# A change to a kernel

A Trainium2 kernel in raw Bass. Each change is traced through the code before it is run; then its result is given, and at the end why.

## The inputs

The reference program's inputs, by name, type and shape:

~~~text
L0_attn_x: float32 [4, 1024, 128]
L0_attn_log_A_diag: float32 [128, 16]
L0_attn_B_w: float32 [16, 128]
L0_attn_C_w: float32 [128, 16]
L0_attn_D_vec: float32 [128]
L0_ffn_ln1_w: float32 [128]
L0_ffn_ln1_b: float32 [128]
L0_ffn_ln2_w: float32 [128]
L0_ffn_ln2_b: float32 [128]
L0_ffn_conv_w: float32 [128, 1, 3]
L0_ffn_attn_w: float32 [128, 384]
L0_ffn_proj_w: float32 [128, 128]
L0_ffn_router_w: float32 [128, 4]
L0_ffn_expert_wv: float32 [4, 128, 1024]
L0_ffn_expert_proj: float32 [4, 512, 128]
~~~

## The kernel

This version passes the check below. Parts that the changes do not touch are left out, as marked.

~~~python
from contextlib import ExitStack
import numpy as np
import concourse.bass as bass
from concourse import mybir
F32 = mybir.dt.float32
BF16 = mybir.dt.bfloat16
U32 = mybir.dt.uint32
ALU = mybir.AluOpType
ACT = mybir.ActivationFunctionType
AX_X = mybir.AxisListType.X
P = 128
NB = 4
T = 1024
D = 128
S = 16
CH = 8
G = D * S // P
NH = 16
HD = 8
HG = 4
KT = T // P
NE = 4
DFF = 512
FT = DFF // P
EPS = 1e-5
TILES = NB * KT + NE
REGION = NB * T + P
ROWS = NE * REGION + NE * P
DI = D + 1
WE = 2 * DFF + FT * D
MASKED = -1e30
ONE_PAIR = float(np.array([0x3F803F80], np.uint32).view(np.float32)[0])
RATE_MAX = 1e4
SCALE = float(1.0 / np.sqrt(np.float32(HD)))
VC = 9
VW = 32
C_IDENT, C_MASKQ, C_MASKK = 0, P, 2 * P
C_COS, C_SIN = 3 * P, 3 * P + T
C_DS = C_SIN + T
C_DD = C_DS + S
C_PU = C_DD + 8
C_PI = C_PU + 1
C_CM = C_PI + CH
C_ONE = C_CM + CH
C_LOW = C_ONE + P
C_K = C_LOW + P
C_TI = C_K + NB * KT
C_ER = C_TI + TILES
C_P = C_ER + NE
C_ID = C_P + 1
C_IDZ = C_ID + NB * CH
C_ALL = C_IDZ + 2 * NE
# ... lines 53 to 81 left out
    def __init__(self, eng, sem):
        self.eng, self.sem, self.base, self.n = eng, sem, 0, 0
    def done(self, ins):
        ins.then_inc(self.sem, 1)
        self.n += 1
    def sync(self):
        self.eng.wait_ge(self.sem, self.base + self.n)
    def link(self, ins):
        self.done(ins)
        self.sync()
def max_units():
    out = []
    for t in range(KT):
        for chunk in range(2 if t >= 4 else 1):
            n = min(P * (t + 1) - 512 * chunk, 512)
            k = 4 if n == 128 else 2 if n == 256 else 1
            out += [(t, 512 * chunk, n, tuple(range(h, h + k)), chunk) for h in range(0, 4, k)]
    return out
def exp_units():
    out = []
    for half in range(2):
        for j in range(4 * (half + 1)):
            q0 = max(P * j, 512 * half)
            n = 512 * (half + 1) - q0
            k = 4 if n <= 256 else 2
            out += [(half, j, q0, n, tuple(range(h, h + k))) for h in range(0, 4, k)]
    return out
MAXU = max_units()
EXPU = exp_units()
def place(n, heads, i):
    at = heads.index(i)
    per = 4 if n == 128 else 2 if n == 256 else 1
    return at // per, (at % per) * n
def layer_kernel(nc, const, x, log_a, b_w, c_w, d_vec, ln1_w, ln1_b, ln2_w, ln2_b, conv_w,
                 attn_w, proj_w, router_w, expert_wv, expert_proj, out):
    ctx = ExitStack()
    with ctx:
        def sb(name, shape, dt=F32):
            return ctx.enter_context(nc.sbuf_tensor(name, shape, dt))
        def sem(name):
            return ctx.enter_context(nc.semaphore(name))
        cst = sb("cst", [P, C_COS])
        small = sb("small", [P, C_ALL - C_DS])
        def con(at, n):
            return small[:, at - C_DS:at - C_DS + n]
# ... lines 127 to 134 left out
        vecs = sb("vecs", [P, 8])
        x1 = sb("x1", [P, NB, CH, D])
        v_all = sb("v_all", [P, NB, KT, NH, VC])
        o_all = sb("o_all", [P, NB, KT, D])
# ... lines 139 to 143 left out
            def __init__(self):
                self.at = region
            def __call__(self, name, shape, dt=F32):
                size = int(np.prod(shape[1:])) * (2 if dt == BF16 else 4)
                t = nc.alloc_sbuf_tensor_at(name, shape, dt, offset=self.at)
                self.at += -(-size // 64) * 64
                assert self.at <= nc.sbuf_usable_end, (name, self.at)
                return t
# ... lines 152 to 206 left out
        turned_c = [rc(f"turned_c{u}", [P, T]) for u in range(2)]
        x2 = [rc(f"x2{u}", [P, CH, D]) for u in range(2)]
        zz = [rc(f"zz{u}", [P, CH, DI]) for u in range(2)]
        stc = [rc(f"stc{u}", [P, CH, 6]) for u in range(2)]
# ... lines 211 to 242 left out
        y_id = [rc(f"y_id{k}", [P, 1], U32) for k in range(4)]
        yg = rc("yg", [P, NB, CH, D])
        assert rc.at <= rb.at - 4 * NE * WE
        ps = ctx.enter_context(nc.psum_tensor("ps", [P, 8, 512], F32))
        def banks(a, n):
            return ps[:, a:a + n, :].rearrange("p a c -> p (a c)")
        q_parts = nc.dram_tensor("q_parts", (NB, NH, 3, HD, T), BF16, kind="Internal").ap()
        k_parts = nc.dram_tensor("k_parts", (NB, NH, 3, HD, T), BF16, kind="Internal").ap()
        h_sorted = nc.dram_tensor("h_sorted", (ROWS, DI), F32, kind="Internal").ap()
        y_rows = nc.dram_tensor("y_rows", (NB * T + 2 * NE * P, D), F32, kind="Internal").ap()
# ... lines 253 to 256 left out
        s_experts = sem("experts_loaded")
# ... lines 258 to 286 left out
        s_cast3 = [sem(f"part3_ready{k}") for k in range(2)]
        s_stored = [sem(f"parts_stored{k}") for k in range(2)]
        s_dve = sem("dve_step")
        s_pool = sem("pool_step")
# ... lines 291 to 311 left out
        s_x2 = sem("x2_ready")
        s_acc = sem("x1_x2_summed")
        s_varc = sem("variance2_ready")
        s_sdc = sem("deviation2_ready")
# ... lines 316 to 323 left out
        s_sdf = [sem(f"deviation3_ready{u}") for u in range(2)]
        s_scat = [sem(f"tokens_scattered{u}") for u in range(2)]
        s_plan = sem("tiles_planned")
        s_tail = sem("tails_cleared")
        s_zrow = sem("zeros_ready")
        s_ysc = sem("expert_out_released")
        s_id = sem("token_numbers_kept")
        s_aT = sem("activations_transposed")
        s_aTc = sem("activations_turned")
        s_zero = sem("spare_rows_cleared")
        s_hrow = [sem(f"tokens_loaded{k}") for k in range(4)]
        s_tT = sem("tokens_transposed")
        s_hTt = sem("tokens_turned")
        s_gv = sem("gate_value_ready")
        s_sg = sem("gate_silu_ready")
        s_av = sem("activations_ready")
        s_yy = sem("expert_out_ready")
        s_yr = sem("expert_out_copied")
        s_yst = [sem(f"expert_out_stored{k}") for k in range(4)]
        s_yg = [sem(f"expert_out_loaded{u}") for u in range(2)]
        s_fin = [sem(f"sum_ready{u}") for u in range(2)]
        s_res = [sem(f"result_ready{u}") for u in range(2)]
        s_out = [sem(f"result_stored{u}") for u in range(2)]
        block = ctx.enter_context(nc.Block())
        VC_CREDIT = ROPE_CREDIT = CAST3_CREDIT = 1
        STORED_CREDIT = 16
        MR_CREDIT, EX_CREDIT, PV_CREDIT, OC_CREDIT, OT_CREDIT = 2, 2, 4, 1, 2
        OUT_CREDIT, RES_CREDIT = 16, 1
        NMU, NEU = len(MAXU), len(EXPU)
        STAGE = 16 * 13
        MROW = 16 * 3
        HALF0 = sum(1 for e in EXPU if e[0] == 0)
        AT_O = (0, 6, 20, 43)
        AT_P = (3, 17, 31, 44)
        AT_Z = (10, 24, 38, 45)
        AT_L = (13, 27, 41, 46)
        AT_R = (15, 29, 42, 47)
        AT_END = 52
        def tile_turn(k, slot):
            if isinstance(k, int):
                return 16 * (k // 4 + 1)
            return 4 * (k - slot) + 16
        @block.sync
        def _(sp):
            for dst, src in (
                (cst[:, :], const[:, 0:C_COS]), (small[:, :], const[:, C_DS:C_ALL]),
                (lg_d[:, :], log_a), (cw_d[:, :], c_w),
                (lg_g[:, :], log_a.rearrange("(g e) s -> g (e s)", e=8)),
                (cw_g[:, :], c_w.rearrange("(g e) s -> g (e s)", e=8)),
                (bw_s[:, :], b_w), (d_one[:, :], d_vec.rearrange("(o d) -> o d", o=1).broadcast_to([P, D])),
            ):
                sp.dma_start(dst, src).then_inc(s_params, 16)
            for u in range(2):
                sp.dma_start(xt[u][:, :, :], x_v[u]).then_inc(s_x[u], 16)
            for dst, src in (
                (w_qkv[:, :], attn_w), (cos[:, :], const[:, C_COS:C_COS + T]),
                (sin[:, :], const[:, C_SIN:C_SIN + T]),
                (w_proj[:, :], proj_w), (w_router[:, :], router_w),
                (vecs[:, 0:1], ln1_w.rearrange("(d o) -> d o", o=1)),
                (vecs[:, 1:2], ln1_b.rearrange("(d o) -> d o", o=1)),
                (vecs[:, 2:3], ln2_w.rearrange("(d o) -> d o", o=1)),
                (vecs[:, 3:4], ln2_b.rearrange("(d o) -> d o", o=1)),
                (vecs[:, 4:7], conv_w.rearrange("c o k -> c (o k)")),
            ):
                sp.dma_start(dst, src).then_inc(s_weights, 16)
            for u in range(2):
                sp.wait_ge(s_y[u], 1)
                sp.dma_start(xt[u][:, :, :], x_v[2 + u]).then_inc(s_x[u], 16)
            with sp.Fori(0, 2) as i:
                for u in range(2):
                    for j, s, credit in ((0, s_cast1, 0), (1, s_cast2, 0), (2, s_cast3, CAST3_CREDIT)):
                        for k, dram in ((0, q_parts), (1, k_parts)):
                            sp.wait_ge(s[k], 2 * i + u + 1 + credit)
                            dst = dram[2 * i + u].rearrange("h j d t -> j h d t")[j]
                            sp.dma_start(dst, part[k][j][:, :]
                                         ).then_inc(s_stored[k], 16)
            for k in range(2):
                sp.wait_ge(s_stored[k], 16 * 3 * NB + STORED_CREDIT)
            def stage(b, g):
                q_g = q_parts[b].rearrange("h j d t -> (j d) h t")[:, 4 * g:4 * g + 4, :]
                k_g = k_parts[b].rearrange("h j d t -> (j d) h t")[:, 4 * g:4 * g + 4, :]
                for i in range(3):
                    sp.dma_start(qs[g][24 * i:24 * i + 24, :, :], q_g).then_inc(s_stage[g], 16)
                    for j in range(3):
                        at = 24 * i + 8 * j
                        sp.dma_start(ks[g][at:at + 8, :, :], k_g[8 * i:8 * i + 8]).then_inc(s_stage[g], 16)
                sp.dma_start(qs[g][96:99, :, :], zero3[:, :].unsqueeze(1).broadcast_to([3, 4, T])
                             ).then_inc(s_stage[g], 16)
            def max_rows(n, g):
                sp.wait_ge(s_mp, n + 1)
                for j in range(3):
                    sp.dma_start(qs[g][96 + j:97 + j, :, :], m_part[j][:, :]).then_inc(s_mrow, 16)
            for g in range(HG):
                sp.wait_ge(s_clear, g + 1)
                stage(0, g)
                if g == 1:
                    for u in range(2):
                        sp.wait_ge(s_vc[u], 2 + VC_CREDIT)
                    for e in range(NE):
                        sp.dma_start(w_exp[:, e, 0:2 * DFF], expert_wv[e]).then_inc(s_experts, 16)
                        sp.dma_start(w_exp[:, e, 2 * DFF:WE].rearrange("p (f d) -> p f d", d=D),
                                     expert_proj[e].rearrange("(f p) d -> p f d", p=P)
                                     ).then_inc(s_experts, 16)
            for g in range(HG):
                if g >= 1:
                    max_rows(g - 1, g - 1)
                if g >= 2:
                    sp.wait_ge(s_es, NEU * (g - 1))
                    stage(1, g - 2)
            with sp.Fori(1, NB - 1) as b:
                for g in range(HG):
                    max_rows(4 * b + g - 1, (g + 3) % 4)
                    sp.wait_ge(s_es, NEU * (4 * b + g - 1))
                    stage(b + 1 if g >= 2 else b, (g + 2) % 4)
            for g in range(HG):
                n = 4 * (NB - 1) + g
                max_rows(n - 1, (g + 3) % 4)
                if g < 2:
                    sp.wait_ge(s_es, NEU * (n - 1))
                    stage(NB - 1, g + 2)
            max_rows(4 * NB - 1, 3)
            sp.wait_ge(s_zrow, 1)
            sp.dma_start(h_sorted[NE * REGION:ROWS, :].rearrange("(e p) d -> p e d", p=P),
                         zrow[:, NE:2 * NE, :]).then_inc(s_zero, 16)
            sp.wait_ge(s_zero, 16)
            sp.wait_ge(s_plan, 1)
            for u in range(2):
                sp.wait_ge(s_scat[u], 16 * 2 * CH)
            sp.wait_ge(s_tail, 16 * NE)
            def load_tile(k, slot, wait=True):
                if wait:
                    sp.wait_ge(s_tT, k - 3)
                    sp.wait_ge(s_id, k - 3)
                row = sp.value_load(tile_row[0:1, bass.ds(k, 1)], min_val=0, max_val=ROWS - P)
                sp.dma_start(h_row[slot][:, :], h_sorted[bass.ds(row, P), :]).then_inc(s_hrow[slot], 16)
            for k in range(4):
                load_tile(k, k, wait=False)
            with sp.Fori(1, TILES // 4) as m:
                for j in range(4):
                    load_tile(4 * m + j, j)
            for k in range(4):
                sp.wait_ge(s_yst[k], tile_turn(TILES - 4 + k, k))
            for i in range(2):
                for u in range(2):
                    b = 2 * i + u
                    if i > 0:
                        sp.wait_ge(s_yg[u], 16 * i)
                    sp.dma_start(yg[:, b, :, :], y_rows[b * T:(b + 1) * T, :].rearrange("(p r) d -> p r d", r=CH)
                                 ).then_inc(s_yg[u], 16)
            with sp.Fori(0, 2) as i:
                for u in range(2):
                    sp.wait_ge(s_res[u], i + 1 + RES_CREDIT)
                    sp.dma_start(out_v[2 * i + u], zz[u][:, :, 0:D]).then_inc(s_out[u], 16)
            for u in range(2):
                sp.wait_ge(s_out[u], 32 + OUT_CREDIT)
        @block.tensor
        def _(pe):
            mm = nc.tensor.matmul
            def tp(out_, in_, k=P):
                return nc.tensor.transpose(out_, in_, ident[0:k, 0:k])
# ... lines 484 to 498 left out
            pe.wait_ge(s_weights, 16 * 10)
            with pe.Fori(0, 2) as i:
                for u in range(2):
                    pe.wait_ge(s_x[u], 16 * i + 16)
# ... lines 503 to 535 left out
                def turn_hz(u):
                    pe.wait_ge(s_hz[u], i + 1)
                    for r in range(CH):
                        last = tp(ps[:, 4 * u + 2 + r // 4, (r % 4) * P:(r % 4 + 1) * P], hz[u][:, r, :])
                    last.then_inc(s_hzt[u], 1)
                def project_qk(u, k):
                    if k == 0:
                        pe.wait_ge(s_hc[u], i + 1)
                    else:
                        pe.wait_ge(s_rope[u], 2 * i + 1 + ROPE_CREDIT)
                    for w, at in ((w_qkv, 0), (w_rot, 2)):
                        for h in range(2):
                            last = mm(ps[:, 4 * u + at + h, :], w[:, k * D:(k + 1) * D],
                                      hc[u][:, 512 * h:512 * h + 512], start=True, stop=True)
                    last.then_inc(s_qk[u], 1)
# ... lines 551 to 565 left out
            MISC, OBANK, MBANK = 5, 4, 6
# ... lines 567 to 602 left out
            def weigh(n, par, idx):
                half, j, q0, nq, heads = EXPU[idx]
                if idx == 0:
                    pe.wait_ge(s_vst, n + 1)
                if j == 0 and heads[0] == 0:
                    pe.wait_ge(s_oc, 2 * n + half + OC_CREDIT)
                pe.wait_ge(s_ex, NEU * n + idx + 1 + EX_CREDIT)
                for a, h in enumerate(heads):
                    last = mm(ps[VW * h:VW * h + VW, OBANK, q0 - 512 * half:512],
                              vs[par][:, j, h, :], pT[idx % 4][:, a * nq:(a + 1) * nq],
                              start=(j == 0), stop=(j == 4 * half + 3), skip_group_check=True)
                last.then_inc(s_pv, 1)
            def turn_max(n, par):
                pe.wait_ge(s_mg, n + 1)
                tp(ps[0:32, MISC, 0:P], mx[par][:, :, :].rearrange("p h t -> p (h t)")).then_inc(s_mt, 1)
            def turn_out(n, half):
                pe.wait_ge(s_oc, 2 * n + half + 1 + OC_CREDIT)
                for t in range(4):
                    last = tp(ps[:, MISC, t * P:(t + 1) * P], oT[half][:, t * P:(t + 1) * P])
                last.then_inc(s_ot, 1)
            def beside(at):
                for b in range(NB):
                    if at == AT_O[b]:
                        turn_o(b)
                    if at == AT_P[b]:
                        project(b)
                    if at == AT_Z[b]:
                        turn_normal(b)
                    if at == AT_L[b]:
                        logits(b)
                    if at == AT_R[b]:
                        count_before(b)
            def turn_o(b):
                pe.wait_ge(s_on, 2 * 4 * (b + 1))
                if b == 0:
                    pe.wait_ge(s_mr, NMU * 4 * NB + MR_CREDIT)
                elif b < NB - 1:
                    pe.wait_ge(s_x2, b)
                else:
                    pe.wait_ge(s_dest, b)
                for t in range(KT):
                    last = tp(ps[:, 6 + t // 4, (t % 4) * P:(t % 4 + 1) * P], o_all[:, b, t, :])
                last.then_inc(s_otr, 1)
            def project(b):
                pe.wait_ge(s_oca, b + 1)
                if b > 0:
                    pe.wait_ge(s_dest, b)
                oc = turned_c[b % 2][:, :].rearrange("c (p r) -> c p r", r=CH)
                for r in range(CH):
                    last = mm(ps[:, 6 + r // 4, (r % 4) * P:(r % 4 + 1) * P], oc[:, :, r], w_proj[:, :],
                              start=(r % 4 == 0), stop=True, skip_group_check=True)
                last.then_inc(s_pj, 1)
            def turn_normal(b):
                pe.wait_ge(s_zz, b + 1)
                if b < 2:
                    pe.wait_ge(s_oca, b + 2)
                for r in range(CH):
                    last = tp(ps[:, 6 + r // 4, (r % 4) * P:(r % 4 + 1) * P], zz[b % 2][:, r, 0:D])
                last.then_inc(s_zt, 1)
            def logits(b):
                pe.wait_ge(s_h2, b + 1)
                for r in range(CH):
                    last = mm(ps[:, 6, r * NE:(r + 1) * NE], turned_c[b % 2][:, r * P:(r + 1) * P],
                              w_router[:, :], start=(r == 0), stop=True, skip_group_check=True)
                last.then_inc(s_lg, 1)
            def count_before(b):
                pe.wait_ge(s_rc, b + 1)
                mm(ps[:, 7, 0:NE], con(C_LOW, P), rowc[:, :], start=True, stop=True, skip_group_check=True)
                mm(ps[:, 7, NE:2 * NE], con(C_ONE, P), rowc[:, :], start=False, stop=True,
                   skip_group_check=True).then_inc(s_rp, 1)
            def step(mn, mb, mg, en, eg, first_exp=False, last_exp=False, at=None):
                done_m = 0
                def maxima(upto):
                    nonlocal done_m
                    while mn is not None and done_m < min(upto, NMU):
                        max_unit(mn, mb, mg, done_m)
                        done_m += 1
# ... lines 680 to 714 left out
            step(3, 0, 3, 1, 1)
            with pe.Fori(1, NB) as b:
                for g in range(HG):
                    step(4 * b + g, b, g, 4 * b + g - 2, (g + 2) % 4)
# ... lines 719 to 721 left out
            turn_out(4 * NB - 1, 1)
            for at in range(2 * NEU, AT_END):
                beside(at)
            pe.wait_ge(s_experts, 16 * 2 * NE)
            pe.wait_ge(s_on, 2 * 4 * NB)
            pe.wait_ge(s_dest, NB)
            HBANK, YBANK = 6, 7
            def expert(k):
                return pe.value_load(tile_expert[0:1, bass.ds(k, 1)], min_val=0, max_val=NE - 1)
            def turn_tile(k, s4):
                pe.wait_ge(s_hrow[s4], tile_turn(k, s4))
                if not isinstance(k, int) or k > 0:
                    pe.wait_ge(s_hTt, k)
                tp(ps[:, HBANK, 0:P], h_row[s4][:, 0:D]).then_inc(s_tT, 1)
            def up(k, s2, first=False):
                e = expert(k)
                pe.wait_ge(s_hTt, k + 1)
                if not first:
                    pe.wait_ge(s_av, k - 1)
                for v in range(2):
                    mm(ps[:, 2 * s2 + v, :], hT_t[s2][:, :], w_exp[:, e, v * DFF:(v + 1) * DFF],
                       start=True, stop=True).then_inc(s_gv, 1)
            def turn_activations(k, s2, first=False):
                pe.wait_ge(s_av, k + 1)
                if not first:
                    pe.wait_ge(s_aTc, k - 1)
                for f in range(FT):
                    last = tp(ps[:, 4 + s2, f * P:(f + 1) * P], act_v[s2][:, f * P:(f + 1) * P])
                last.then_inc(s_aT, 1)
            def down(k, s2, first=False):
                e = expert(k)
                pe.wait_ge(s_aTc, k + 1)
                if not first:
                    pe.wait_ge(s_yr, k)
                for f in range(FT):
                    at = 2 * DFF + f * D
                    last = mm(ps[:, YBANK, 0:D], act_T[s2][:, f, :], w_exp[:, e, at:at + D],
                              start=(f == 0), stop=(f == FT - 1))
                last.then_inc(s_yy, 1)
            def work(k, j, start=4):
                up(k, j % 2, first=(start < 2))
                if start > 0:
                    turn_activations(k - 1, (j + 1) % 2, first=(start < 3))
                turn_tile(k + 1, (j + 1) % 4)
                if start > 1:
                    down(k - 2, j % 2, first=(start < 3))
            turn_tile(0, 0)
            for k in range(4):
                work(k, k, k)
            with pe.Fori(1, TILES // 4 - 1) as m:
                for j in range(4):
                    work(4 * m + j, j)
            for j in range(3):
                work(TILES - 4 + j, j)
            up(TILES - 1, 1)
            turn_activations(TILES - 2, 0)
            down(TILES - 3, 1)
            turn_activations(TILES - 1, 1)
            down(TILES - 2, 0)
            down(TILES - 1, 1)
        @block.scalar
        def _(act):
            A = nc.scalar.activation
            for u in range(2):
                act.sem_inc(s_stored[u], STORED_CREDIT)
            act.sem_inc(s_pv, PV_CREDIT)
            act.sem_inc(s_ot, OT_CREDIT)
            act.wait_ge(s_params, 16 * 8)
            A(lg_d[:, :], lg_d[:, :], ACT.Exp)
            A(lg_g[:, :], lg_g[:, :], ACT.Exp).then_inc(s_set_act, 1)
            act.wait_ge(s_set_dve, 2)
            A(pu[:, :], aT[:, :], ACT.Exp, scale=small[:, C_PU - C_DS:C_PU - C_DS + 1])
            for r in range(CH):
                at = C_PI - C_DS + r
                A(pi[:, r, :], aT[:, :], ACT.Exp, scale=small[:, at:at + 1])
                last = A(ph[:, r, :], aG[:, :], ACT.Exp, scale=-float(r + 1))
            last.then_inc(s_set_act, 1)
            act.wait_ge(s_weights, 16 * 10)
            act.wait_ge(s_set_dve, 3)
            with act.Fori(0, 2) as i:
                for u in range(2):
                    act.wait_ge(s_xtr[u], i + 1)
# ... lines 804 to 817 left out
                for u in range(2):
                    m = 2 * i + u
                    for k in range(2):
                        act.wait_ge(s_sum[k], m + 1)
                        act.wait_ge(s_stored[k], 48 * m + STORED_CREDIT)
                        A(part[k][0][:, :], tq[k][:, :], ACT.Copy).then_inc(s_cast1[k], 1)
                    for k in range(2):
# ... lines 825 to 832 left out
            def negate_max(n, first=False):
                act.wait_ge(s_mt, n + 1)
                if not first:
                    act.wait_ge(s_mp, n)
                A(m_neg[:, :], ps[0:32, 5, 0:P], ACT.Copy, scale=-1.0).then_inc(s_mn, 1)
            def copy_out(n, half):
                units = HALF0 if half == 0 else NEU
                act.wait_ge(s_pv, NEU * n + units + PV_CREDIT)
                act.wait_ge(s_ot, 2 * n + half - 1 + OT_CREDIT)
                A(oT[half][:, :], ps[:, 4, :], ACT.Copy).then_inc(s_oc, 1)
            def beside(at):
                for b in range(NB):
                    if at == AT_O[b] + 1:
                        if b == 0:
                            act.wait_ge(s_es, NEU * (4 * NB - 2))
# ... lines 848 to 850 left out
                        A(turned_c[b % 2][:, :], banks(6, 2), ACT.Copy).then_inc(s_oca, 1)
                    if at == AT_P[b] + 4:
                        act.wait_ge(s_varc, b + 1)
                        A(scc[b % 2][:, 0, :], mvc[b % 2][:, :, 1], ACT.Sqrt, bias=eps_t[:, 0:1]).then_inc(s_sdc, 1)
                    if at == AT_Z[b] + 1 + 3 * (b == 3):
                        act.wait_ge(s_zt, b + 1)
                        A(turned_c[b % 2][:, :], banks(6, 2), ACT.Identity, scale=vecs[:, 2:3],
# ... lines 858 to 875 left out
                    if k == 8 and max_n is not None:
                        negate_max(max_n)
                copy_out(n, 1)
            negate_max(0, first=True)
            exps(0, 1)
            exps(1, 2)
            with act.Fori(1, NB) as b:
                for g in range(HG):
                    exps(4 * b + g - 2, 4 * b + g - 1)
            exps(4 * NB - 2, 4 * NB - 1, at=0)
            exps(4 * NB - 1, None, at=NEU)
            for at in range(2 * NEU, AT_END):
                beside(at)
            def turned(k, s2, first=False):
                act.wait_ge(s_tT, k + 1)
                if not first:
                    act.wait_ge(s_gv, 2 * (k - 1))
                A(hT_t[s2][:, :], ps[:, 6, 0:P], ACT.Identity, scale=vecs[:, 2:3], bias=vecs[:, 3:4]
                  ).then_inc(s_hTt, 1)
            def silu(k, s2, first=False):
                act.wait_ge(s_gv, 2 * k + 1)
                if not first:
                    act.wait_ge(s_av, k - 1)
                A(gate[s2][:, :], ps[:, 2 * s2, :], ACT.Silu).then_inc(s_sg, 1)
            def activations_turned(k, s2, first=False):
                act.wait_ge(s_aT, k + 1)
                if not first:
                    act.wait_ge(s_yy, k - 1)
                A(act_T[s2][:, :, :].rearrange("p f t -> p (f t)"), ps[:, 4 + s2, :], ACT.Copy
                  ).then_inc(s_aTc, 1)
            def work(k, j, start=4):
                silu(k, j % 2, first=(start < 2))
                if start > 0:
                    activations_turned(k - 1, (j + 1) % 2, first=(start < 3))
                turned(k + 1, (j + 1) % 2, first=(start < 1))
            turned(0, 0, first=True)
            for k in range(4):
                work(k, k, k)
            with act.Fori(1, TILES // 4 - 1) as m:
                for j in range(4):
                    work(4 * m + j, j)
            for j in range(3):
                work(TILES - 4 + j, j)
            silu(TILES - 1, 1)
            activations_turned(TILES - 2, 0)
            activations_turned(TILES - 1, 1)
            with act.Fori(0, 2) as i:
                for u in range(2):
                    act.wait_ge(s_varf[u], i + 1)
                    A(scc[u][:, 0, :], mvc[u][:, :, 1], ACT.Sqrt, bias=eps_t[:, 0:1]).then_inc(s_sdf[u], 1)
        @block.vector
        def _(dve):
            V = nc.vector
            chain = Chain(dve, s_dve)
            for u in range(2):
                dve.sem_inc(s_cast3[u], CAST3_CREDIT)
            def merge_halves(to, stats, tmp):
                m0, m1, v0, v1 = (stats[:, :, c] for c in (1, 4, 2, 5))
                V.tensor_tensor(tmp[:, 0, :], m0, m1, ALU.add)
                V.tensor_tensor(tmp[:, 1, :], m0, m1, ALU.subtract)
                chain.link(V.tensor_tensor(tmp[:, 2, :], v0, v1, ALU.add))
                V.tensor_scalar(to[:, :, 0], tmp[:, 0, :], 0.5, None, ALU.mult)
                chain.link(V.scalar_tensor_tensor(out=tmp[:, 3, :], in0=tmp[:, 1, :], scalar=0.25,
                                                  in1=tmp[:, 1, :], op0=ALU.mult, op1=ALU.mult))
                return V.scalar_tensor_tensor(out=to[:, :, 1], in0=tmp[:, 2, :], scalar=1.0 / D,
                                              in1=tmp[:, 3, :], op0=ALU.mult, op1=ALU.add)
            V.memset(eps_t[:, :], EPS)
            V.memset(b_pad[:, :], 0.0)
# ... lines 944 to 949 left out
            V.tensor_copy(mask_k[:, :], cst[:, C_MASKK:C_MASKK + P])
            V.tensor_scalar(d_one[:, :], d_one[:, :], 1.0, None, ALU.add)
            V.tensor_copy(c_rep[:, :, :], cw_d[:, :].unsqueeze(1).broadcast_to([P, CH, S]))
            dve.wait_ge(s_set_act, 1)
# ... lines 954 to 981 left out
            A_CHAIN = 16
            base = chain.n
            with dve.Fori(0, 2) as i:
                chain.base, chain.n = base + A_CHAIN * i, 0
                for u in range(2):
# ... lines 987 to 992 left out
                for u in range(2):
                    dve.wait_ge(s_u[u], i + 1)
                    chain.link(V.tensor_tensor_scan(hs[u][:, 1:G * P + 1], decay[:, :, :].rearrange("p g c -> p (g c)"),
                                                    banks(4 * u, 4), 0.0, ALU.mult, ALU.add))
                    V.memset(hs[u][:, 0:G * P].rearrange("p (g c) -> p g c", c=P)[:, :, 0:1], 0.0
                             ).then_inc(s_scan[u], 1)
                for u in range(2):
# ... lines 1000 to 1011 left out
                    for r in range(CH):
                        V.tensor_scalar(x1[:, 2 * i + u, r, :].rearrange("p (g e) -> p g e", e=8), y[:, r, :, :],
                                        mv[u][:, r, 0:1], sc[u][:, 1, r:r + 1], ALU.subtract, ALU.mult)
                    dve.wait_ge(s_sd[u], 2 * i + 2)
                    V.reciprocal(sc[u][:, 5, :], sc[u][:, 4, :]).then_inc(s_x1[u], 1)
                def convolve(u):
                    dve.wait_ge(s_hT[u], i + 1)
                    for k in range(3):
                        if k == 0:
                            ins = V.tensor_scalar(hc[u][:, :], hT[u][:, 0:T], vecs[:, 4:5], None, ALU.mult)
                        else:
                            ins = V.scalar_tensor_tensor(out=hc[u][:, :], in0=hT[u][:, k:T + k],
                                                         scalar=vecs[:, 4 + k:5 + k], in1=hc[u][:, :],
                                                         op0=ALU.mult, op1=ALU.add)
                        if k < 2:
                            chain.link(ins)
                        else:
                            ins.then_inc(s_hc[u], 1)
                def turn(u, k):
                    dve.wait_ge(s_qk[u], 2 * i + k + 1)
                    dve.wait_ge(s_cast3[k], 2 * i + u + CAST3_CREDIT)
                    V.tensor_tensor(tq[k][:, :], banks(4 * u, 2), cos[:, :], ALU.mult)
                    V.tensor_tensor(tr[k][:, :], banks(4 * u + 2, 2), sin[:, :], ALU.mult
                                    ).then_inc(s_rope[u], 1)
                    dve.wait_ge(s_rope[u], 2 * i + k + 1 + ROPE_CREDIT)
                    V.tensor_tensor(tq[k][:, :], tq[k][:, :], tr[k][:, :], ALU.add).then_inc(s_sum[k], 1)
                convolve(0)
                turn(0, 0)
# ... lines 1040 to 1050 left out
            def reduce_unit(n, par, idx):
                t, k0, nk, heads, chunk = MAXU[idx]
                dve.wait_ge(s_ms, NMU * n + idx + 1)
                m = len(heads)
                dst = mx[par][:, heads[0]:heads[0] + m, t] if chunk == 0 else \
                    mxb[par][:, heads[0]:heads[0] + m, t - 4]
                V.tensor_reduce(dst, ps[:, 6 + idx % 2, 0:m * nk].rearrange("p (h k) -> p h k", h=m),
                                AX_X, ALU.max).then_inc(s_mr, 1)
            def combine(n, par):
                dve.wait_ge(s_mr, NMU * (n + 1) + MR_CREDIT)
                V.tensor_tensor(mx[par][:, :, 4:8], mx[par][:, :, 4:8], mxb[par][:, :, :], ALU.max
                                ).then_inc(s_mg, 1)
            def normalise(n, b, eg, half):
                dve.wait_ge(s_ot, 2 * n + half + 1 + OT_CREDIT)
                o = ps[:, 5, :].rearrange("p (t h d) -> p t h d", t=4, h=4)
                chain.link(V.reciprocal(rden[half][:, :, :], o[:, :, :, HD]))
                dst = o_all[:, b, 4 * half:4 * half + 4, 32 * eg:32 * eg + 32].rearrange(
                    "p t (h d) -> p t h d", d=HD)
                V.tensor_tensor(dst, o[:, :, :, 0:HD], rden[half][:, :, :].unsqueeze(3).broadcast_to([P, 4, 4, HD]),
                                ALU.mult).then_inc(s_on, 1)
# ... lines 1071 to 1088 left out
            B_CHAIN = 8
            base = chain.base + chain.n
            with dve.Fori(1, NB) as b:
                chain.base, chain.n = base + B_CHAIN * (b - 1), 0
                for g in range(HG):
# ... lines 1094 to 1097 left out
            def moments(u, signal):
                for r in range(CH):
                    last = V.bn_stats(stc[u][:, r, :], x2[u][:, r, :])
                chain.link(last)
                merge_halves(mvc[u], stc[u], hvc[u]).then_inc(signal, 1)
            def normal(u, signal):
                chain.link(V.reciprocal(scc[u][:, 1, :], scc[u][:, 0, :]))
                for r in range(CH):
                    last = V.tensor_scalar(zz[u][:, r, 0:D], x2[u][:, r, :], mvc[u][:, r, 0:1],
                                           scc[u][:, 1, r:r + 1], ALU.subtract, ALU.mult)
                last.then_inc(signal, 1)
            def add_and_normalise(b):
# ... lines 1110 to 1114 left out
                if b > 1:
                    dve.wait_ge(s_acc, b - 1)
                V.tensor_tensor(x2[u][:, :, :], x1[:, b, :, :],
                                banks(6, 2).rearrange("p (r d) -> p r d", d=D), ALU.add).then_inc(s_x2, 1)
                dve.wait_ge(s_x2, b + 1)
                moments(u, s_varc)
# ... lines 1121 to 1127 left out
            def pick_experts(b):
# ... lines 1129 to 1131 left out
                chain.link(V.tensor_tensor(pick[:, :, :], lg, lmax[:, :].unsqueeze(2).broadcast_to([P, CH, NE]),
                                           ALU.is_ge))
                chain.link(V.tensor_scalar(left[:, :], pick[:, :, 0], -1.0, 1.0, ALU.mult, ALU.add))
                for e in range(1, NE):
                    chain.link(V.tensor_tensor(pick[:, :, e], pick[:, :, e], left[:, :], ALU.mult))
                    if e < NE - 1:
                        chain.link(V.tensor_tensor(left[:, :], left[:, :], pick[:, :, e], ALU.subtract))
                V.tensor_reduce(rowc[:, :], pick[:, :, :].rearrange("p r e -> p e r"), AX_X, ALU.add
                                ).then_inc(s_rc, 1)
                for e in range(NE):
                    last = V.tensor_tensor_scan(incl[:, :, e], pick[:, :, e], zero8[:, :], 0.0, ALU.add, ALU.add)
                chain.link(last)
            def choose_rows(b):
                dve.wait_ge(s_rp, b + 1)
                chain.link(V.tensor_tensor(offs[:, :], ps[:, 7, 0:NE], count[:, :], ALU.add))
                V.tensor_tensor(count[:, :], ps[:, 7, NE:2 * NE], count[:, :], ALU.add)
                chain.link(V.tensor_tensor(offs[:, :], offs[:, :], con(C_ER, NE), ALU.add))
                chain.link(V.tensor_tensor(incl[:, :, :], incl[:, :, :],
                                           offs[:, :].unsqueeze(1).broadcast_to([P, CH, NE]), ALU.add))
                chain.link(V.tensor_tensor(incl[:, :, :], incl[:, :, :], pick[:, :, :], ALU.mult))
                chain.link(V.tensor_reduce(rank[:, :], incl[:, :, :], AX_X, ALU.add))
                V.tensor_copy(dest[:, b, :], rank[:, :]).then_inc(s_dest, 1)
            for at in range(AT_END):
                n = 4 * NB - 2 + at // NEU
                if at in (2, NEU + 2, 2 * NEU):
# ... lines 1157 to 1159 left out
                for b in range(NB):
                    if at == AT_P[b]:
                        add_and_normalise(b)
                    if at == AT_L[b]:
                        pick_experts(b)
                    if at == AT_R[b]:
                        choose_rows(b)
            chain.link(V.memset(zrow[:, :, :], 0.0))
            V.tensor_copy(zrow[:, :, D:DI].bitcast(U32), con(C_IDZ, 2 * NE).unsqueeze(2)).then_inc(s_zrow, 1)
            V.tensor_tensor(above[:, :, :], count[:, :].unsqueeze(2).broadcast_to([P, NE, NB * KT]),
                            con(C_K, NB * KT).unsqueeze(1).broadcast_to([P, NE, NB * KT]), ALU.is_gt)
            chain.link(V.tensor_scalar(offs[:, :], count[:, :], con(C_P, 1), None, ALU.add))
            V.tensor_reduce(tiles_e[:, :], above[:, :, :], AX_X, ALU.add)
            chain.link(V.tensor_tensor(last_row[:, :], offs[:, :], con(C_ER, NE), ALU.add))
            chain.link(V.tensor_scalar(tail[:, :], last_row[:, :], 1.0, None, ALU.add))
            chain.link(V.tensor_copy(cum_e[:, :], tiles_e[:, :]))
            for e in range(1, NE):
                chain.link(V.tensor_tensor(cum_e[:, e:e + 1], cum_e[:, e:e + 1], cum_e[:, e - 1:e], ALU.add))
            V.tensor_scalar(jump_e[:, :], tiles_e[:, :], -float(P), float(REGION), ALU.mult, ALU.add)
            chain.link(V.tensor_tensor(past[:, :, :], con(C_TI, TILES).unsqueeze(2).broadcast_to([P, TILES, NE]),
                                       cum_e[:, :].unsqueeze(1).broadcast_to([P, TILES, NE]), ALU.is_ge))
            chain.link(V.tensor_tensor(past_j[:, :, :], past[:, :, :],
                                       jump_e[:, :].unsqueeze(1).broadcast_to([P, TILES, NE]), ALU.mult))
            V.tensor_reduce(tile_f[:, 0, :], past[:, :, :], AX_X, ALU.add)
            chain.link(V.tensor_reduce(tile_f[:, 1, :], past_j[:, :, :], AX_X, ALU.add))
            V.tensor_scalar(tile_expert[:, :], tile_f[:, 0, :], float(NE - 1), None, ALU.min)
            V.scalar_tensor_tensor(out=tile_row[:, :], in0=con(C_TI, TILES), scalar=float(P), in1=tile_f[:, 1, :],
                                   op0=ALU.mult, op1=ALU.add).then_inc(s_plan, 1)
            def weigh_values(k, s2, first=False):
                dve.wait_ge(s_gv, 2 * k + 2)
                dve.wait_ge(s_sg, k + 1)
                if not first:
                    dve.wait_ge(s_aT, k - 1)
                V.tensor_tensor(act_v[s2][:, :], ps[:, 2 * s2 + 1, :], gate[s2][:, :], ALU.mult
                                ).then_inc(s_av, 1)
            def keep_numbers(k, s4, first=False):
                dve.wait_ge(s_hrow[s4], tile_turn(k, s4))
                if not first:
                    dve.wait_ge(s_yst[s4], tile_turn(k, s4) - 16)
                V.tensor_copy(y_id[s4][:, :], h_row[s4][:, D:DI].bitcast(U32)).then_inc(s_id, 1)
            def copy_y(k, s4, first=False):
                dve.wait_ge(s_yy, k + 1)
                if not first:
                    dve.wait_ge(s_yst[s4], tile_turn(k, s4) - 16)
                V.tensor_copy(y_row[s4][:, :], ps[:, 7, 0:D]).then_inc(s_yr, 1)
            for k in range(8):
                weigh_values(k, k % 2, first=(k < 2))
                keep_numbers(k, k % 4, first=(k < 4))
                if k > 1:
                    copy_y(k - 2, (k - 2) % 4, first=(k - 2 < 4))
            with dve.Fori(2, TILES // 4) as m:
                for j in range(4):
                    weigh_values(4 * m + j, j % 2)
                    keep_numbers(4 * m + j, j)
                    copy_y(4 * m + j - 2, (j + 2) % 4)
            copy_y(TILES - 2, 2)
            copy_y(TILES - 1, 3)
            dve.wait_ge(s_acc, NB)
            F_CHAIN = 8
            base = chain.base + chain.n
            with dve.Fori(0, 2) as i:
                chain.base, chain.n = base + F_CHAIN * i, 0
                for u in range(2):
                    dve.wait_ge(s_yg[u], 16 * (i + 1))
                    dve.wait_ge(s_res[u], i + RES_CREDIT)
                    V.tensor_tensor(x2[u][:, :, :], yg[:, 2 * i + u, :, :], x1[:, 2 * i + u, :, :], ALU.add
                                    ).then_inc(s_fin[u], 1)
                for u in range(2):
                    dve.wait_ge(s_fin[u], i + 1)
                    moments(u, s_varf[u])
                for u in range(2):
                    dve.wait_ge(s_out[u], 16 * i + OUT_CREDIT)
                    dve.wait_ge(s_sdf[u], i + 1)
                    dve.wait_ge(s_varf[u], i + 1)
                    normal(u, s_res[u])
                assert chain.n == F_CHAIN, chain.n
        @block.gpsimd
        def _(pool):
            G_ = nc.gpsimd
            for u in range(2):
                pool.sem_inc(s_out[u], OUT_CREDIT)
                pool.sem_inc(s_res[u], RES_CREDIT)
            G_.memset(ones[:, :], 1.0).then_inc(s_pool, 1)
            G_.memset(v_all[:, :, :, :, :].rearrange("p b t h c -> p (b t h c)"), 1.0).then_inc(s_pool, 1)
            pool.wait_ge(s_weights, 16 * 10)
            for k in range(2):
                w = w_qkv[:, k * D:(k + 1) * D].rearrange("c (h a d) -> c h a d", a=2, d=HD // 2)
                r = w_rot[:, k * D:(k + 1) * D].rearrange("c (h a d) -> c h a d", a=2, d=HD // 2)
                G_.tensor_copy(r[:, :, 0, :], w[:, :, 1, :])
                G_.tensor_copy(r[:, :, 1, :], w[:, :, 0, :])
            pool.wait_ge(s_set_act, 2)
            G_.tensor_copy(decay[:, :, :], ph[:, CH - 1, :].unsqueeze(2).broadcast_to([P, G, P])
                           ).then_inc(s_pool, 1)
            pool.wait_ge(s_pool, 3)
            G_.memset(decay[:, :, 0:1], 0.0).then_inc(s_set_pool, 1)
            with pool.Fori(0, 2) as i:
                for u in range(2):
                    pool.wait_ge(s_xtr[u], i + 1)
                    G_.tensor_tensor(xt[u][:, :, :], xt[u][:, :, :], d_one[:, :].unsqueeze(1).broadcast_to([P, CH, D]),
                                     ALU.mult).then_inc(s_xd[u], 1)
                for u in range(2):
                    pool.wait_ge(s_x1[u], i + 1)
                    G_.tensor_tensor(hz[u][:, :, :], x1[:, 2 * i + u, :, :],
                                     sc[u][:, 5, :].unsqueeze(2).broadcast_to([P, CH, D]), ALU.mult
                                     ).then_inc(s_hz[u], 1)
                for u in range(2):
                    m = 2 * i + u
                    for k in range(2):
                        pool.wait_ge(s_sum[k], m + 1)
                        pool.wait_ge(s_cast1[k], m + 1)
                        G_.tensor_tensor(tr[k][:, :], tq[k][:, :], part[k][0][:, :], ALU.subtract
                                         ).then_inc(s_rest1[k], 1)
                    for k in range(2):
                        pool.wait_ge(s_rest1[k], m + 1)
                        pool.wait_ge(s_cast2[k], m + 1)
                        G_.tensor_tensor(part[k][2][:, :], tr[k][:, :], part[k][1][:, :], ALU.subtract
                                         ).then_inc(s_cast3[k], 1)
            for u in range(2):
                pool.wait_ge(s_stored[u], 16 * 3 * NB + STORED_CREDIT)
                pool.wait_ge(s_vc[u], 2 + VC_CREDIT)
            for n in range(2):
                G_.memset(vs[n][:, :, :, :].rearrange("p t h c -> p (t h c)"), 0.0).then_inc(s_vclear, 1)
            def values(n, b, g):
                pool.wait_ge(s_vclear, 2)
                G_.tensor_copy(vs[g % 2][:, :, :, 0:VC], v_all[:, b, :, 4 * g:4 * g + 4, :]
                               ).then_inc(s_vst, 1)
            def max_parts(n, first=False):
                pool.wait_ge(s_mn, n + 1)
                if not first:
                    pool.wait_ge(s_mrow, MROW * n)
                G_.tensor_tensor(m_part[0][:, :], m_neg[:, :], ones[:, :], ALU.mult).then_inc(s_mpc, 1)
                pool.wait_ge(s_mpc, 3 * n + 1)
                G_.tensor_tensor(m_res[:, :], m_neg[:, :], m_part[0][:, :], ALU.subtract).then_inc(s_mpc, 1)
                pool.wait_ge(s_mpc, 3 * n + 2)
                G_.tensor_tensor(m_part[1][:, :], m_res[:, :], ones[:, :], ALU.mult).then_inc(s_mpc, 1)
                pool.wait_ge(s_mpc, 3 * n + 3)
                G_.tensor_tensor(m_part[2][:, :], m_res[:, :], m_part[1][:, :], ALU.subtract).then_inc(s_mp, 1)
            values(0, 0, 0)
            values(1, 0, 1)
            for g in range(HG):
# ... lines 1300 to 1302 left out
                max_parts(g, first=(g == 0))
            with pool.Fori(1, NB) as b:
                for g in range(HG):
                    n = 4 * b + g
                    pool.wait_ge(s_pv, NEU * (n - 1) + PV_CREDIT)
                    values(n, b, g)
                    max_parts(n)
            for b in range(NB):
                if b > 0:
                    pool.wait_ge(s_x2, b)
                    G_.tensor_tensor(x1[:, b - 1, :, :], x1[:, b - 1, :, :], x2[(b - 1) % 2][:, :, :], ALU.add
                                     ).then_inc(s_acc, 1)
                pool.wait_ge(s_dest, b + 1)
                pool.wait_ge(s_zz, b + 1)
                for r in range(CH):
                    G_.indirect_dma_start(
                        out=h_sorted, out_offset=bass.IndirectOffsetOnAxis(ap=dest[:, b, r:r + 1], axis=0),
                        in_=zz[b % 2][:, r, :], in_offset=None).then_inc(s_scat[b % 2], 16)
            pool.wait_ge(s_plan, 1)
            for e in range(NE):
                G_.indirect_dma_start(out=h_sorted, out_offset=bass.IndirectOffsetOnAxis(ap=tail[:, e:e + 1], axis=0),
                                      in_=zrow[:, e, :], in_offset=None).then_inc(s_tail, 16)
            pool.wait_ge(s_x2, NB)
            G_.tensor_tensor(x1[:, NB - 1, :, :], x1[:, NB - 1, :, :], x2[(NB - 1) % 2][:, :, :], ALU.add
                             ).then_inc(s_acc, 1)
            def scatter_tile(k, s4):
                pool.wait_ge(s_id, k + 1)
                pool.wait_ge(s_yr, k + 1)
                pool.sem_inc(s_ysc, 1)
                G_.indirect_dma_start(out=y_rows, out_offset=bass.IndirectOffsetOnAxis(ap=y_id[s4][:, 0:1], axis=0),
                                      in_=y_row[s4][:, :], in_offset=None).then_inc(s_yst[s4], 16)
            with pool.Fori(0, TILES // 4) as m:
                for j in range(4):
                    scatter_tile(4 * m + j, j)
_INS = ["L0_attn_x", "L0_attn_log_A_diag", "L0_attn_B_w", "L0_attn_C_w", "L0_attn_D_vec", "L0_ffn_ln1_w",
        "L0_ffn_ln1_b", "L0_ffn_ln2_w", "L0_ffn_ln2_b", "L0_ffn_conv_w", "L0_ffn_attn_w", "L0_ffn_proj_w",
        "L0_ffn_router_w", "L0_ffn_expert_wv", "L0_ffn_expert_proj"]
_OUTS = [((NB, T, D), "float32")]
def kernel(**inputs):
    import numpy as _np
    import concourse.bacc as _bacc
    from concourse import mybir as _mybir
    from concourse.bass_utils import run_bass_kernel_spmd as _run
    nc = _bacc.Bacc("TRN2", target_bir_lowering=False, num_devices=1)
    arrays, args = {}, []
    for name, a in [("constants", constants())] + [(n, inputs[n]) for n in _INS]:
        a = _np.ascontiguousarray(a)
        arrays[f"in_{name}_dram"] = a
        args.append(nc.dram_tensor(f"in_{name}_dram", a.shape, _mybir.dt.from_np(a.dtype), kind="ExternalInput").ap())
    for i, (shape, dtype) in enumerate(_OUTS):
        dt = _mybir.dt.from_np(_np.dtype(dtype))
        args.append(nc.dram_tensor(f"out_{i}_dram", shape, dt, kind="ExternalOutput").ap())
    layer_kernel(nc, *args)
    r = _run(nc, [arrays], core_ids=[0])
    return r.results[0]["out_0_dram"]
~~~

## The check

Each version is built for the chip and then run in the instruction-level simulator with its race detector on. The run must end, and the outputs must be finite and agree with the reference within bounds. A version can fail by a data race, a semaphore race, a deadlock, NaN or inf, wrong values, a read of memory that it has not written, or a refusal by the build. The simulator fills memory that was never written with NaN and refuses most reads of bytes that still belong to an earlier tile.

## Change 1, to the kernel above

~~~diff
--- before.py
+++ after.py
@@ -353,12 +353,12 @@
         STAGE = 16 * 13
         MROW = 16 * 3
         HALF0 = sum(1 for e in EXPU if e[0] == 0)
-        AT_O = (0, 6, 20, 43)
-        AT_P = (3, 17, 31, 44)
-        AT_Z = (10, 24, 38, 45)
-        AT_L = (13, 27, 41, 46)
-        AT_R = (15, 29, 42, 47)
-        AT_END = 52
+        AT_O = (0, 5, 16, 40)
+        AT_P = (2, 13, 24, 41)
+        AT_Z = (8, 19, 30, 42)
+        AT_L = (10, 21, 32, 43)
+        AT_R = (12, 23, 34, 44)
+        AT_END = 48
         def tile_turn(k, slot):
             if isinstance(k, int):
                 return 16 * (k // 4 + 1)
@@ -398,7 +398,7 @@
                             sp.dma_start(dst, part[k][j][:, :]
                                          ).then_inc(s_stored[k], 16)
             for k in range(2):
-                sp.wait_ge(s_stored[k], 16 * 3 * NB + STORED_CREDIT)
+                sp.wait_ge(s_stored[k], 16 * 3 * (NB - 1) + STORED_CREDIT)
             def stage(b, g):
                 q_g = q_parts[b].rearrange("h j d t -> (j d) h t")[:, 4 * g:4 * g + 4, :]
                 k_g = k_parts[b].rearrange("h j d t -> (j d) h t")[:, 4 * g:4 * g + 4, :]
@@ -418,6 +418,7 @@
                 stage(0, g)
                 if g == 1:
                     for u in range(2):
+                        sp.wait_ge(s_stored[u], 16 * 3 * NB + STORED_CREDIT)
                         sp.wait_ge(s_vc[u], 2 + VC_CREDIT)
                     for e in range(NE):
                         sp.dma_start(w_exp[:, e, 0:2 * DFF], expert_wv[e]).then_inc(s_experts, 16)
@@ -760,9 +761,9 @@
                 last.then_inc(s_yy, 1)
             def work(k, j, start=4):
                 up(k, j % 2, first=(start < 2))
+                turn_tile(k + 1, (j + 1) % 4)
                 if start > 0:
                     turn_activations(k - 1, (j + 1) % 2, first=(start < 3))
-                turn_tile(k + 1, (j + 1) % 4)
                 if start > 1:
                     down(k - 2, j % 2, first=(start < 3))
             turn_tile(0, 0)
@@ -905,9 +906,9 @@
                   ).then_inc(s_aTc, 1)
             def work(k, j, start=4):
                 silu(k, j % 2, first=(start < 2))
+                turned(k + 1, (j + 1) % 2, first=(start < 1))
                 if start > 0:
                     activations_turned(k - 1, (j + 1) % 2, first=(start < 3))
-                turned(k + 1, (j + 1) % 2, first=(start < 1))
             turned(0, 0, first=True)
             for k in range(4):
                 work(k, k, k)
@@ -1214,20 +1215,13 @@
                     copy_y(4 * m + j - 2, (j + 2) % 4)
             copy_y(TILES - 2, 2)
             copy_y(TILES - 1, 3)
-            dve.wait_ge(s_acc, NB)
             F_CHAIN = 8
             base = chain.base + chain.n
             with dve.Fori(0, 2) as i:
                 chain.base, chain.n = base + F_CHAIN * i, 0
                 for u in range(2):
-                    dve.wait_ge(s_yg[u], 16 * (i + 1))
-                    dve.wait_ge(s_res[u], i + RES_CREDIT)
-                    V.tensor_tensor(x2[u][:, :, :], yg[:, 2 * i + u, :, :], x1[:, 2 * i + u, :, :], ALU.add
-                                    ).then_inc(s_fin[u], 1)
-                for u in range(2):
                     dve.wait_ge(s_fin[u], i + 1)
                     moments(u, s_varf[u])
-                for u in range(2):
                     dve.wait_ge(s_out[u], 16 * i + OUT_CREDIT)
                     dve.wait_ge(s_sdf[u], i + 1)
                     dve.wait_ge(s_varf[u], i + 1)
@@ -1334,6 +1328,13 @@
             with pool.Fori(0, TILES // 4) as m:
                 for j in range(4):
                     scatter_tile(4 * m + j, j)
+            pool.wait_ge(s_acc, NB)
+            with pool.Fori(0, 2) as i:
+                for u in range(2):
+                    pool.wait_ge(s_yg[u], 16 * (i + 1))
+                    pool.wait_ge(s_res[u], i + RES_CREDIT)
+                    G_.tensor_tensor(x2[u][:, :, :], yg[:, 2 * i + u, :, :], x1[:, 2 * i + u, :, :], ALU.add
+                                     ).then_inc(s_fin[u], 1)
 _INS = ["L0_attn_x", "L0_attn_log_A_diag", "L0_attn_B_w", "L0_attn_C_w", "L0_attn_D_vec", "L0_ffn_ln1_w",
         "L0_ffn_ln1_b", "L0_ffn_ln2_w", "L0_ffn_ln2_b", "L0_ffn_conv_w", "L0_ffn_attn_w", "L0_ffn_proj_w",
         "L0_ffn_router_w", "L0_ffn_expert_wv", "L0_ffn_expert_proj"]
~~~

### Trace

1. The hunks, in order.
- The `AT_*` tables and `AT_END` move the `beside` work (banks 6 and 7, `turned_c`, `zz`, `x2`).
- SP's wait on `s_stored[k]` before staging drops from full to three batches.
- A full wait on `s_stored[u]` is added at `g == 1`, before the `w_exp` loads.
- PE `work`: `turn_tile` now precedes `turn_activations`.
- ACT `work`: `turned` now precedes `activations_turned`.
- DVE loses the `s_acc` wait and the final add, and runs moments and normal per `u`.
- Pool gains the final add into `x2`, with waits on `s_acc`, `s_yg` and `s_res`.

2. Unit counts. In `exp_units`, half 0 gives 2+2+1+1 = 6. Half 1 gives ten units for j 0..4, then 2+1+1, so 14. `NEU` = 20, and the tail begins at 40. The last printed ACT position is `AT_Z[3] + 1 + 3` = 46, and `AT_P[3] + 4` = 45. Both lie below `AT_END` = 48, so no printed piece is dropped.

3. Banks 6 and 7 through batches 0 and 1. `turn_o(0)` at 0 waits for every `s_mr`. ACT copies at 1 and `project(0)` at 2 waits `s_oca` 1. DVE adds at 2, and `turn_o(1)` at 5 waits `s_x2` 1. At ACT 6 the loop over b meets the sqrt of batch 0 first, then the copy of batch 1. The old tables coincided the same way at 7. `turn_normal(0)` at 8 waits `s_oca` 2. Logits at 10 wait `s_h2`, the count at 12 waits `s_rc`, and `project(1)` at 13 waits `s_dest` 1. Each bank reuse is held by a semaphore rather than by position.

4. The later batches. `turn_o(2)` at 16 waits `s_x2` 2, raised by the DVE add at 13. `turn_normal(1)` at 19 waits `s_oca` 3, from ACT 17. `project(2)` at 24 waits `s_dest` 2, from DVE 23. `turn_o(3)` at 40 waits `s_on` 32 and `s_dest` 3. PE has issued `turn_out(4 * NB - 1, 1)` before the tail loop, and DVE reaches its last normalising position at 40, so that is met. `turned_c[0]` is rewritten for batch 2 only after `s_x2` 2, which follows `choose_rows(0)` and hence `logits(0)`.

5. Can the tighter positions close a cycle? DVE does something at 2, 22 and 40 in left-out lines, presumably `normalise`, which waits `s_ot`. PE's `project(2)` at 24 needs DVE past 22, so the previous head's `turn_out` must sit in PE's `step` before unit 4 of the second head. `turn_o(1)` at 5 sets a similar bound in the first. The old tables show only that it comes no later than 6. The bodies of `step` and `exps` are left out, so this stays a risk and not a finding. Pool does not close one on printed lines: `s_acc` 1 is first needed by DVE at 24, and `max_parts(15)` needs `negate_max(15)` from ACT unit 8 of the first head.

6. The earlier staging. Can 144+16 be met by batch 3 completions while batch 0 is unfinished? ACT runs `act.wait_ge(s_stored[k], 48 * m + STORED_CREDIT)` before cast1 of m. For m = 3 that is 160, reached while only nine stores are issued. SP issues batch 3 only after `s_cast1[k]` reaches 4. So batches 0 to 2 have landed by then, and the DMA page's warning about several DMAs sharing one semaphore does not bite. The SP wait of 160 is met by exactly those increments.

7. What do the early stages overlap? `stage(0, 0)` and `stage(0, 1)` read `q_parts[0]` and `k_parts[0]`, while batch 3 stores write other DRAM rows. The stores also read `part`, and whether `qs` or `ks` share its bytes depends on left-out allocations. `s_clear` still guards each stage. The full wait of 192+16 = 208 stands before `w_exp` is written and before `stage(NB - 1, ...)` reads batch 3. Nothing printed shows an overlap.

8. PE expert order. For middle k = 9: `up(9)` waits `s_hTt` 10; `turn_tile(10)` waits its row and `s_hTt` 10, so bank 6 has been drained. `turn_activations(8)` waits `s_av` 9 and `s_aTc` 7. `down(7)` waits `s_aTc` 8 and `s_yr` 7. ACT does `silu(9)`, then `turned(10)` waiting `s_tT` 11 and `s_gv` 18, so `up(8)` has finished with `hT_t[0]`. `activations_turned(8)` then waits `s_aT` 9 and `s_yy` 7.

9. Does the row load for tile 10 depend on PE work now placed later? It needs `s_tT` 7 and `s_id` 7. `keep_numbers(6)` follows `weigh_values(6)`, which needs `s_aT` 5, and waits for the scatter of tile 2, whose `copy_y(2)` came two turns earlier. All of that PE work precedes `turn_tile(10)`. The first trips skip the missing terms through `first`, and the last trip, `work(TILES - 2)`, turns `TILES - 1`; the epilogue is untouched.

10. Final add on Pool. It reads `yg` and `x1` and writes `x2`, all SBUF fp32, so the operands suit GpSimd. `pool.wait_ge(s_acc, NB)` closes the read of `x1[:, 3]` after its own accumulation. `s_yg` 16 then 32 closes `yg`. For i = 0, DVE's old reads of `x2` finished before `s_zz` 4, which Pool had waited for. For i = 1, `s_res[u]` must reach 2, raised by `normal(u)` of trip 0.

11. DVE's end. `s_fin[u]` i+1 covers the `x2` read. Removing `s_acc` is covered because `s_fin` follows it on Pool. Links per `u` are one in `moments`, two in `merge_halves` and one in `normal`, so 4 each and 8 in all, matching `F_CHAIN`. ACT's order u = 0, 1 matches `s_varf`. `zz[u]` waits `s_out`, and the token scatters are covered through SP's `s_scat`, then `s_yg`, then `s_fin`. Trip 1 rewrites `mvc[u]` after `s_sdf` of trip 0 was seen. No cycle appears.

12. Weighing. The riskiest new memory access is Pool's write of `x2[u]`, closed by `pool.wait_ge(s_res[u], i + RES_CREDIT)` and the earlier `s_zz`. Remaining doubt is a deadlock through the unseen positions in `step`, and then aliasing of `qs` with `part`. The printed lines support a forecast that the version passes.

Verdict before the run: it passes the check (chance of passing: 80 in 100).

### Result

The version passed the check.

## Why change 1 passed

A near version failed with a data race:

~~~text
RaceCondition: Single-core race (core 0)
WRITE(w_exp_131) without proper synchronization with prior op READ(part0_0_75) that updates parts_stored0 to 176, but this WRITE only waited on parts_stored0 >= 160. Both are SDMA packets (numbered per (queue, engine) ring, over the whole run, in the order their producers registered them): prior is packets on HWDGE queue of SP (qSPDynamicHW) engines 0,1,2,3,4,5,6,7,8,9,10,11,12,13,14,15 (#40 on engine 0); current is packets on HWDGE queue of SP (qSPDynamicHW) engines 0,1,2,3,4,5,6,7,8,9,10,11,12,13,14,15 (#77 on engine 0): the two DMAs spray these bytes over their engines differently (or the s [cut]
[cut]
~~~

From that version to this one:

~~~diff
--- before.py
+++ after.py
@@ -419,4 +419,5 @@
                 if g == 1:
                     for u in range(2):
+                        sp.wait_ge(s_stored[u], 16 * 3 * NB + STORED_CREDIT)
                         sp.wait_ge(s_vc[u], 2 + VC_CREDIT)
                     for e in range(NE):
@@ -425,6 +426,4 @@
                                      expert_proj[e].rearrange("(f p) d -> p f d", p=P)
                                      ).then_inc(s_experts, 16)
-            for k in range(2):
-                sp.wait_ge(s_stored[k], 16 * 3 * NB + STORED_CREDIT)
             for g in range(HG):
                 if g >= 1:
~~~

The change lets staging begin at `16 * 3 * (NB - 1) + STORED_CREDIT` = 144 + 16 = 160, so the last batch's stores may still be reading `part[k][j]`. The place most easily broken is the expert load issued from the same queue at `g == 1`. The message shows that a `w_exp` write conflicts with a read of `part0_0`; the allocations are left out of the print.

The near version had only the 160 wait before those loads. Its full wait stood after the staging loop, so it came too late. The message says exactly this: the read raises `parts_stored0` to 176, while the write waited for 160. The value 176 is 160 + 16, the first store of batch 3 from `part[0][0]`.

This version puts `sp.wait_ge(s_stored[u], 16 * 3 * NB + STORED_CREDIT)`, 192 + 16 = 208, ahead of the loads, for both `u`. All twelve stores per semaphore have then landed. In the kernel before the change, the full wait ahead of all staging gave the same protection.

The rule comes from the message and from the Trainium skill's DMA page: two DMAs through one queue that spray the shared bytes over their engines differently are not ordered by the queue, and a wait for the first one's full completion count orders the second behind it. The same wait still precedes `stage(NB - 1, ...)`, which reads batch 3.

On a chip. No chip run of this version is shown, and a pass in the simulator leaves that open.

The trace in hindsight. The forecast was right. Step 7 decided it: the wait of 208 "stands before `w_exp` is written". Step 6 supports it, since batch 3 is issued only once `s_cast1[k]` is 4, so 160 means batches 0 to 2 have landed. Step 7 left open which buffers share bytes with `part`; the near version's message names `w_exp`. Step 12 ranked Pool's `x2[u]` write riskiest, though the near run broke at the expert load. Step 5 rested on the left-out `step` and `exps`, and step 4's reuse of `turned_c[0]` partly on left-out ACT lines. The pass settles for the simulator the deadlock doubt and the doubt over `qs` sharing bytes with `part`.

To carry over. When a full wait on DMA stores is weakened so that later work starts early, check every later write that may reuse the stores' source buffer, as well as the reads of the stored data. Before each of them that nothing else orders behind those stores must stand a wait for a count that proves the stores it depends on complete: 208 before the `w_exp` writes and the reads of batch 3, while 160 is enough for the reads of batch 0.
